# A change to a kernel

A Trainium2 kernel in Tile. Each change is traced through the code before it is run; then its result is given, and at the end why.

## The inputs

From the reference program:

~~~python
kernel_name = 'mk_conv_seq_d2_conv_nchw256_82dc86'
~~~

The reference program's inputs, by name, type and shape:

~~~text
x: float32 [2, 256, 64, 64]
L0_conv_conv_w: float32 [64, 256, 3, 3]
L0_conv_conv_b: float32 [64]
L0_conv_bn_gamma: float32 [64]
L0_conv_bn_beta: float32 [64]
L0_conv_bn_mean: float32 [64]
L0_conv_bn_var: float32 [64]
L0_conv_prelu_w: float32 [1]
L1_conv_g_w: float32 [128, 256]
L1_conv_g_b: float32 [128]
L1_conv_theta_w: float32 [128, 256]
L1_conv_theta_b: float32 [128]
L1_conv_phi_w: float32 [128, 256]
L1_conv_phi_b: float32 [128]
L1_conv_wf_w: float32 [1, 256]
L1_conv_wf_b: float32 [1]
L1_conv_wz_w: float32 [256, 128]
L1_conv_wz_b: float32 [256]
L1_conv_bn_gamma: float32 [256]
L1_conv_bn_beta: float32 [256]
L1_conv_bn_mean: float32 [256]
L1_conv_bn_var: float32 [256]
~~~

## The kernel

This version passes the check below. Parts that the changes do not touch are left out, as marked.

~~~python
from contextlib import ExitStack
import concourse.bass as bass
from concourse import mybir
from concourse.bass import ds, ts
from concourse.masks import make_identity
from concourse._compat import with_exitstack
F32 = mybir.dt.float32
BF16 = mybir.dt.bfloat16
I32 = mybir.dt.int32
U32 = mybir.dt.uint32
I16 = mybir.dt.int16
AF = mybir.ActivationFunctionType
ALU = mybir.AluOpType
AX = mybir.AxisListType
PSUM = bass.MemoryType.PSUM
DRAM = bass.MemoryType.DRAM
P = 128
HW = 64
N = HW * HW
CB = 512
NCB = N // CB
NT = N // P
CT = 2
CR = 64
CI = 128
G = 2
EPS = 1e-5
HALVINGS = 26
# ... lines 29 to 40 stand in the diff
    nc = tc.nc
    with ExitStack() as keep:
        flag = keep.enter_context(tc.tile_pool(name="flag", bufs=1))
        rows_i = flag.tile([1, 1], I32, name="rows_i")
        sparse_path(tc, a, out, rows_i)
        n = nc.values_load(
            rows_i[0:1, 0:1],
            min_val=0,
            max_val=1 << 16,
# ... lines 50 to 56 left out
class Beside:
    def __init__(self):
        self.pieces, self.now = [], 0.0
    def add(self, at, piece):
        self.pieces.append((at + self.now, piece))
        self.pieces.sort(key=lambda p: p[0])
    def step(self, dt):
        self.now += dt
        while self.pieces and self.pieces[0][0] <= self.now:
            self.pieces.pop(0)[1]()
    def rest(self):
        while self.pieces:
            self.pieces.pop(0)[1]()
@with_exitstack
def sparse_path(ctx: ExitStack, tc, a, out, rows_i):
    nc = tc.nc
    x = a["x"]
    B = x.shape[0]
    const = ctx.enter_context(tc.tile_pool(name="const", bufs=1))
    xpool = ctx.enter_context(tc.tile_pool(name="xpool", bufs=1))
    one = ctx.enter_context(tc.tile_pool(name="one", bufs=1))
    room = ctx.enter_context(tc.tile_pool(name="room", bufs=1))
    work = ctx.enter_context(tc.tile_pool(name="work", bufs=2))
    small = ctx.enter_context(tc.tile_pool(name="small", bufs=1))
    dram = ctx.enter_context(tc.tile_pool(name="dram", bufs=1, space=DRAM))
# ... lines 82 to 92 stand in the diff
        xv = x[b].rearrange("(k p) n -> p k n", p=P)
        for r0, r1 in PARTS:
            for kc in range(CT):
                cols = ds(r0 * HW, (r1 - r0) * HW)
                nc.sync.dma_start(out=x_sb[:, kc, cols], in_=xv[:, kc, cols])
        xs.append(x_sb)
    v1 = const.tile([P, 5, CT], F32, name="v1")
    nc.sync.dma_start(out=v1, in_=a["vec1"])
    vci = const.tile([P, 5], F32, name="vci")
    nc.sync.dma_start(out=vci, in_=a["vec_ci"])
    gw_sb = const.tile([P, CT, CG], F32, name="gw_sb")
    nc.sync.dma_start(out=gw_sb[:, :, 0:CI], in_=a["g_wt"].rearrange("(k p) o -> p k o", p=P))
    gb_sb = const.tile([P, CG], F32, name="gb_sb")
    nc.sync.dma_start(out=gb_sb[:, 0:CI], in_=a["g_b"].to_broadcast((P, CI)))
    wz_sb = const.tile([P, CT * P], F32, name="wz_sb")
    nc.sync.dma_start(out=wz_sb, in_=a["wz_wt"])
    tp = room.tile([P, 3, CT * P], F32, name="tp", tag="S6")
# ... lines 110 to 112 left out
    s1 = const.tile([P, CT], F32, name="s1")
    b1 = const.tile([P, CT], F32, name="b1")
    wb = tp[:, 2].rearrange("p (d o) -> p d o", d=2)
    wc = small.tile([P, CT, CI], F32, name="wc", tag="wc")
    def weights():
        nc.vector.tensor_scalar_add(s1, v1[:, 4, :], EPS)
        nc.scalar.activation(s1, s1, AF.Sqrt)
        nc.vector.reciprocal(s1, s1)
        nc.vector.tensor_mul(s1, s1, v1[:, 1, :])
        nc.vector.tensor_sub(b1, v1[:, 0, :], v1[:, 3, :])
        nc.vector.tensor_mul(b1, b1, s1)
        nc.vector.tensor_add(b1, b1, v1[:, 2, :])
        for d in range(2):
            nc.vector.tensor_copy(wb[:, d], vci[:, 2 + d : 3 + d].to_broadcast([P, CI]))
        for kc in range(CT):
            nc.vector.tensor_copy(wc[:, kc], b1[:, kc : kc + 1].to_broadcast([P, CI]))
    def weight_products():
        pw = ps_av.tile([P, 2, CT + 1], F32, name="pw", tag="av")
        for kc in range(CT):
            nc.tensor.matmul(pw[:, 0, kc : kc + 1], lhsT=ph_sb[:, ts(kc, P)], rhs=vci[:, 3:4], start=True, stop=True)
# ... lines 133 to 139 stand in the diff
        pc = ps_av.tile([P, CG], F32, name="pc", tag="av")
        for kc in range(CT):
            nc.tensor.matmul(pc, lhsT=wc[:, kc], rhs=gw_sb[:, kc], start=(kc == 0), stop=(kc == CT - 1))
# ... lines 143 to 149 stand in the diff
            u, v = us[:, 0, kc], us[:, 1, kc]
            nc.vector.tensor_add(v, w5[:, kc, :, 0], w5[:, kc, :, 2])
            nc.vector.tensor_add(u, v, w5[:, kc, :, 1])
            nc.vector.tensor_sub(v, v, w5[:, kc, :, 1])
        nc.vector.tensor_scalar_mul(us, us, 0.5)
    def taps(j, kc, dy):
        return us[:, j - 1, kc, dy] if j in (1, 2) else w5[:, kc, dy, j - j // 2]
    def combine(b, vs, part, engine, edge, between=lambda: None):
        r0, r1 = PARTS[part]
        xe = xs[b].rearrange("p k (h w d) -> p k h w d", w=HH, d=2)[:, :, r0:r1]
        x0, x1 = xe[:, :, :, :, 0], xe[:, :, :, :, 1]
        v = [t[:, :, r0:r1] for t in vs]
# ... lines 162 to 176 left out
    def pairs(b):
        return [room.tile([P, CT, HW, HH], F32, name=f"v{j}_{b}", tag=f"S{j}") for j in range(4)]
    def conv(b, vs, beside, ahead):
        e = room.tile([P, NCB, CB], F32, name=f"e_{b}", tag=f"S{4 + b}")
        R = CB // HW
        for jp in range(NCB // 2):
            ahead(jp)
            ps = ps_sim.tile([P, 4, R * HH], F32, name=f"cv_{b}_{jp}", tag="sim")
            for j in (0, 3, 1, 2):
                for i, (dy, kc) in enumerate((dy, kc) for dy in (1, 0, 2) for kc in range(CT)):
                    for h in range(2):
                        r = R * (2 * jp + h)
                        r0, r1 = max(r, 1 - dy), min(r + R, HW + 1 - dy)
                        nc.tensor.matmul(
                            ps[ts(h, CR), j, (r0 - r) * HH : (r1 - r) * HH],
                            lhsT=taps(j, kc, dy),
                            rhs=vs[j][:, kc, r0 + dy - 1 : r1 + dy - 1],
# ... lines 194 to 196 left out
                    beside.step(0.44)
            c = work.tile([P, 2, R * HH], F32, name=f"c_{b}_{jp}", tag="wa")
            nc.scalar.activation(c[:, 0], ps[:, 1], AF.Identity, bias=b0, scale=s0)
            nc.scalar.activation(c[:, 1], ps[:, 2], AF.Identity, scale=s0)
            y = work.tile([P, R * HH, 2], F32, name=f"y_{b}_{jp}", tag="wb")
# ... lines 202 to 206 left out
            t = work.tile([P, CB], F32, name=f"t_{b}_{jp}", tag="wa")
# ... lines 208 to 212 left out
    def thresholds(b, e, beside):
# ... lines 214 to 217 left out
            ps = ps_sim.tile([P, 2, 4, P], F32, name=f"tr_{b}_{jp}", tag="sim")
# ... lines 219 to 223 left out
            es = work.tile([P, 2, 4, CR], F32, name=f"es_{b}_{jp}", tag="wa")
# ... lines 225 to 227 left out
            sq = work.tile([P, 2, 4, CR], F32, name=f"sq_{b}_{jp}", tag="wb")
# ... lines 229 to 235 left out
        lim = small.tile([P, NT], F32, name=f"lim_{b}", tag="lim", bufs=2)
# ... lines 237 to 239 left out
        ps = ps_sim.tile([P, UN], F32, name=f"{name}_{b}_{q}", tag="sim")
# ... lines 241 to 263 left out
        nc.vector.tensor_tensor(tot, tot, lim.rearrange(two, d=2)[:, :, 0], ALU.is_le)
# ... lines 265 to 272 left out
    def listed(b, et, flag, got, beside, where):
        d = {}
        def counts():
            pp = ps_av.tile([P, 3, P], F32, name=f"pp_{b}", tag="av")
            nc.tensor.matmul(pp[:, 0, 0:NT], lhsT=tri, rhs=flag, start=True, stop=True)
            nc.tensor.matmul(pp[:, 1, 0:NT], lhsT=onesq, rhs=flag, start=True, stop=True)
            nc.tensor.transpose(pp[0:NT, 2], flag, ident)
            run = small.tile([P, NT], F32, name=f"run_{b}", tag="run")
            nc.vector.tensor_tensor_scan(run, onesq[:, 0:NT], pp[:, 1, 0:NT], 0.0, ALU.mult, ALU.add)
            nc.vector.tensor_scalar(left[:, b, 0:1], run[:, NT - 1 : NT], float(KB * P), None, ALU.is_gt)
            pos = small.tile([P, NT], F32, name=f"pos_{b}", tag="pos")
            nc.vector.tensor_sub(pos, run, pp[:, 1, 0:NT])
            nc.vector.tensor_add(pos, pos, pp[:, 0, 0:NT])
            keep = small.tile([NT, P], BF16, name=f"keep_{b}", tag="keep")
            nc.vector.tensor_scalar(keep, pp[0:NT, 2], -1.0, 2.0, ALU.mult, ALU.add)
            hi = small.tile([P, NT], F32, name=f"hi_{b}", tag="hi")
            nc.vector.tensor_scalar(hi, pos, float(P), None, ALU.is_ge)
            for k in range(2, KB):
                nc.vector.scalar_tensor_tensor(hi, pos, float(k * P), hi, ALU.is_ge, ALU.add)
            lo = small.tile([P, NT], F32, name=f"lo_{b}", tag="lo")
            nc.vector.scalar_tensor_tensor(lo, hi, -float(P), pos, ALU.mult, ALU.add)
            off = small.tile([P, NT], F32, name=f"off_{b}", tag="off")
            nc.vector.tensor_scalar(off, flag, -float(2 * N), float(2 * N), ALU.mult, ALU.add)
            nc.vector.tensor_add(lo, lo, off)
            om = room.tile([P, 2, N], BF16, name=f"om_{b}", tag="S6")
            ohl = om[:, 0].rearrange("p (t q) -> p t q", q=P)
            nc.vector.tensor_tensor(
                ohl,
                iota[:, None, :].to_broadcast([P, NT, P]),
                lo[:, :, None].to_broadcast([P, NT, P]),
                ALU.is_equal,
            )
            ohh = small.tile([P, NT, KB], F32, name=f"ohh_{b}", tag="ohh")
            nc.vector.tensor_tensor(
                ohh,
                iota[:, None, 0:KB].to_broadcast([P, NT, KB]),
                hi[:, :, None].to_broadcast([P, NT, KB]),
                ALU.is_equal,
            )
            val = small.tile([P, NT, 3, KB], BF16, name=f"val_{b}", tag="val")
            nc.vector.tensor_mul(val[:, :, 0], ohh, iota[:, 0:NT, None].to_broadcast([P, NT, KB]))
            nc.vector.tensor_scalar(val[:, :, 1], ohh, lane, None, ALU.mult)
            nc.vector.tensor_copy(val[:, :, 2], ohh)
            d.update(ohl=ohl, val=val, keep=keep, mask=om[:, 1])
        def keeping():
            kd = dram.tile([1, N], BF16, name=f"kd_{b}")
            nc.sync.dma_start(out=kd.rearrange("o (t p) -> (o t) p", p=P), in_=d["keep"])
            mask = d["mask"]
            nc.sync.dma_start(out=mask, in_=kd.to_broadcast((P, N)))
            got["mask"] = mask
        def numbers():
            ohl, val = d["ohl"], d["val"]
            pj = ps_av.tile([P, 3, KB], F32, name=f"pj_{b}", tag="av")
            for t in range(NT):
                nc.tensor.matmul(pj, lhsT=ohl[:, t], rhs=val[:, t], start=(t == 0), stop=(t == NT - 1))
            lst = small.tile([P, 3, KB], F32, name=f"lst_{b}", tag="lst")
            nc.vector.tensor_copy(lst, pj)
            row = small.tile([P, KB], F32, name=f"row_{b}", tag="row")
# ... lines 331 to 337 stand in the diff
                nc.gpsimd.indirect_dma_start(out=eb[:, k, 0], out_offset=None, in_=et, in_offset=at)
            for k in range(KB):
                at = bass.IndirectOffsetOnAxis(ap=idx[:, k : k + 1], axis=0)
                nc.gpsimd.indirect_dma_start(
                    out=xb[:, k],
                    out_offset=None,
                    in_=a["xt"].rearrange("b n c -> (b n) c"),
                    in_offset=at,
                    element_offset=b * N * CT * P,
                )
            d.update(lst=lst, xb=xb, eb=eb)
            keeping()
        def columns():
            xb, eb = d["xb"], d["eb"]
            nc.scalar.copy(eb[:, :, 1], eb[:, :, 0])
            pe = ps_av.tile([P, KB, P], F32, name=f"pe_{b}", tag="av")
            for k in range(KB):
                nc.tensor.transpose(pe[:, k], eb[:, k].rearrange("p d c -> p (d c)"), ident)
            ec = one.tile([P, KB, P], F32, name=f"ec_{b}", tag="ec")
            nc.scalar.copy(ec, pe)
            for k in range(KB):
                nc.scalar.mul(xb[:, k], xb[:, k], d["lst"][:, 2, k : k + 1])
            got.update(xb=xb, ec=ec)
        beside.add(where, counts)
        beside.add(where + 11.0, numbers)
        beside.add(where + 28.0, columns)
    def doubled(b, got, beside, at, gap):
        def part(ct, q):
            held = small.tile([P, 1], F32, name=f"held_{b}_{ct}_{q}", tag="held")
            nc.gpsimd.tensor_copy(held, beside.mark)
            xq = xs[b][:, ct, ts(q, UN)]
            nc.gpsimd.tensor_tensor(out=xq, in0=xq, in1=got["mask"][:, ts(q, UN)], op=ALU.mult)
        for q in range(NU):
            for ct in range(CT):
                beside.add(at + (CT * q + ct) * gap, lambda ct=ct, q=q: part(ct, q))
    def rows(b, e, got, beside, pace):
        mq = one.tile([P, KB, NU * 8], F32, name=f"mq_{b}", tag="mq")
        m8 = small.tile([P, KB, 8], F32, name=f"m8_{b}", tag="m8")
        zs = [room.tile([P, N], F32, name=f"z_{b}_{k}", tag=f"S{k}") for k in range(KB)]
        got.update(zs=zs)
        nbs = {}
        def one_unit(k, q):
            ps = unit(b, e, f"rw{k}", lambda h: got["ec"][ts(h, CR), k], q)
            nc.scalar.copy(zs[k][:, ts(q, UN)], ps)
            nc.vector.max(mq[:, k, ts(q, 8)], zs[k][:, ts(q, UN)])
        def threshold(k):
            nc.vector.max(m8[:, k], mq[:, k])
            z8 = small.tile([P, 8], F32, name=f"z8_{b}_{k}", tag="z8", bufs=2)
# ... lines 386 to 389 left out
            tau = small.tile([P, 1], F32, name=f"tau_{b}_{k}", tag="tau", bufs=2)
            nc.vector.tensor_reduce(tau, cs, AX.X, ALU.max)
            nc.vector.tensor_tensor(left[:, b, 1 + k : 2 + k], z8[:, 7:8], tau, ALU.is_gt)
            nb = small.tile([P, 1], F32, name=f"nb_{b}_{k}", tag="nb", bufs=4)
            nc.vector.scalar_tensor_tensor(nb, tau, -1.0, m8[:, k, 0:1], ALU.mult, ALU.subtract)
            nbs[k] = nb
        def relu(k, q):
            z = zs[k][:, ts(q, UN)]
            if q % 2 == 0:
                nc.scalar.activation(z, z, AF.Relu, bias=nbs[k])
            else:
                nc.vector.tensor_scalar(z, z, nbs[k], 0.0, ALU.add, ALU.max)
        for k in range(KB):
            for q in range(NU):
                beside.add((k * NU + q) * pace, lambda k=k, q=q: one_unit(k, q))
            beside.add((k + 1) * NU * pace, lambda k=k: threshold(k))
            for q in range(NU):
                beside.add(((k + 1) * NU + q) * pace + 0.3, lambda k=k, q=q: relu(k, q))
    def attend(b, got, beside):
        xb, zs = got["xb"], got["zs"]
        for j in range(NCB):
            ps = ps_sim.tile([P, CT, CB], F32, name=f"av_{b}_{j}", tag="sim")
            for ct in range(CT):
                for k in range(KB):
                    nc.tensor.matmul(
                        ps[:, ct],
                        lhsT=xb[:, k, ts(ct, P)],
                        rhs=zs[k][:, ts(j, CB)],
                        start=(k == 0),
                        stop=(k == KB - 1),
                    )
                beside.step(3.6)
            for ct in range(CT):
                dst = xs[b][:, ct, ts(j, CB)]
                nc.vector.scalar_tensor_tensor(dst, ps[:, ct], b1[:, ct : ct + 1], dst, ALU.add, ALU.add)
            beside.mark = dst[:, 0:1]
    def project(b, ga, m0, m1):
        ps = ps_av.tile([P, 3, CG], F32, name=f"g_{b}_{m0}", tag="av")
        for m in range(m0, m1):
            for kc in range(CT):
                nc.tensor.matmul(
                    ps[:, m - m0],
                    lhsT=xs[b][:, kc, ts(m, P)],
                    rhs=gw_sb[:, kc, :],
                    start=(kc == 0),
                    stop=(kc == CT - 1),
                )
# ... lines 437 to 456 stand in the diff
                nc.tensor.matmul(d[ct], lhsT=wz_sb[:, ts(ct, P)], rhs=d["yT"], start=True, stop=True)
        def summed():
            for ct in range(CT):
# ... lines 460 to 628 stand in the diff
                for h in range(2):
                    nc.tensor.matmul(
# ... lines 631 to 646 stand in the diff
        nc.gpsimd.tensor_scalar_mul(out, x, f)
    got = [{}, {}]
    beside = Beside()
    v = pairs(0)
    combine(0, v, 0, nc.vector, on_dve, tap_sums)
    s0 = const.tile([P, 1], F32, name="s0")
    b0 = const.tile([P, 1], F32, name="b0")
    nc.vector.tensor_scalar_add(s0, v0[:, 4:5], EPS)
    nc.scalar.activation(s0, s0, AF.Sqrt)
# ... lines 656 to 664 left out
    ident = const.tile([P, P], F32, name="ident")
    make_identity(nc, ident)
    onesq = const.tile([P, P], F32, name="onesq")
    nc.vector.memset(onesq, 1.0)
    tri = const.tile([P, P], F32, name="tri")
    nc.gpsimd.affine_select(
        out=tri, in_=onesq, pattern=[[1, P]], compare_op=ALU.is_gt, fill=0.0, base=0, channel_multiplier=-1
    )
    def counted(name, n, by_partition):
        t = const.tile([P, n], I32, name=f"{name}_i")
# ... lines 675 to 682 left out
    lane = as_f32("lane", counted("lane", 1, True), 1)
    low = const.tile([P, P], F32, name="low")
    nc.gpsimd.affine_select(
        out=low, in_=onesq, pattern=[[-1, P]], compare_op=ALU.is_gt, fill=0.0, base=0, channel_multiplier=1
# ... lines 687 to 690 left out
    left = const.tile([P, B, 1 + KB], F32, name="left")
    last = len(PARTS) - 1
    e0 = conv(0, v, beside, lambda jp: combine(0, v, jp + 1, nc.vector, on_dve) if 0 < jp < last else None)
    beside.rest()
    v = pairs(1)
    t0 = thresholds(0, e0, beside)
    nc.gpsimd.tensor_copy(small.tile([P, 1], F32, name="held", tag="held"), t0[3][:, 0:1])
# ... lines 698 to 702 left out
    flag = survey(0, e0, *t0[1:], beside)
    listed(0, t0[0], flag, got[0], beside, 3.0)
    e1 = conv(1, v, beside, lambda jp: None)
    beside.rest()
    rows(0, e0, got[0], beside, 3.6)
    doubled(0, got[0], beside, 25.0, 8.0)
    t1 = thresholds(1, e1, beside)
    flag = survey(1, e1, *t1[1:], beside)
    beside.rest()
    listed(1, t1[0], flag, got[1], beside, 3.0)
    doubled(1, got[1], beside, 28.0, 6.0)
# ... lines 714 to 729 stand in the diff
        pf, lhsT=onesq[:, 0:1], rhs=left.rearrange("p b k -> p (b k)"), start=True, stop=True
    )
    rows_f = small.tile([1, 1], F32, name="rows_f", tag="rows")
    nc.vector.tensor_reduce(rows_f, pf, AX.X, ALU.add)
    nc.vector.tensor_copy(rows_i, rows_f)
@with_exitstack
def dense_path(
    ctx: ExitStack,
    tc,
    x: bass.AP,
    conv_w: bass.AP,
    vec0: bass.AP,
    g_wt: bass.AP,
    g_b: bass.AP,
    theta_w: bass.AP,
    phi_w: bass.AP,
    vec_ci: bass.AP,
    wz_wt: bass.AP,
    vec1: bass.AP,
    out: bass.AP,
):
    nc = tc.nc
    B = x.shape[0]
    const = ctx.enter_context(tc.tile_pool(name="const", bufs=1))
    xpool = ctx.enter_context(tc.tile_pool(name="xpool", bufs=2))
    one = ctx.enter_context(tc.tile_pool(name="one", bufs=1))
    big = ctx.enter_context(tc.tile_pool(name="big", bufs=4))
    work = ctx.enter_context(tc.tile_pool(name="work", bufs=2))
    small = ctx.enter_context(tc.tile_pool(name="small", bufs=3))
    ps_sim = ctx.enter_context(tc.tile_pool(name="ps_sim", bufs=2, space=PSUM))
    ps_av = ctx.enter_context(tc.tile_pool(name="ps_av", bufs=3, space=PSUM))
    ps_fl = ctx.enter_context(tc.tile_pool(name="ps_fl", bufs=1, space=PSUM))
    w_sb = const.tile([P, CT, 9, 2, CR], F32, name="w_sb")
    for kc in range(CT):
        for d in range(2):
            nc.gpsimd.dma_start(out=w_sb[:, kc, :, d, :], in_=conv_w[ts(kc, P)])
# ... lines 766 to 771 left out
    gw_sb = const.tile([P, CT, CI + 1], F32, name="gw_sb")
    nc.gpsimd.dma_start(out=gw_sb[:, :, 0:CI], in_=g_wt.rearrange("(k p) o -> p k o", p=P))
    gb_sb = const.tile([P, CI + 1], F32, name="gb_sb")
    nc.gpsimd.dma_start(out=gb_sb[:, 0:CI], in_=g_b.to_broadcast((P, CI)))
# ... lines 776 to 779 left out
    wz_sb = const.tile([P, CT * P], F32, name="wz_sb")
# ... lines 781 to 789 left out
    ident = const.tile([P, P], F32, name="ident")
# ... lines 791 to 806 left out
    s1 = const.tile([P, CT], F32, name="s1")
# ... lines 808 to 819 left out
    wa = const.tile([P, CT, P], F32, name="wa")
    for kc in range(CT):
        pw = ps_av.tile([P, CB], F32, name=f"pw_{kc}", tag="av")
        nc.tensor.matmul(pw[:, 0:P], lhsT=th_sb[:, ts(kc, P)], rhs=wtb, start=True, stop=True)
        nc.vector.tensor_copy(wa[:, kc, :], pw[:, 0:P])
        pp = ps_av.tile([P, CB], F32, name=f"pp_{kc}", tag="av")
# ... lines 826 to 831 left out
    def conv(b):
        x4 = xs[b].rearrange("p k (h w) -> p k h w", w=HW)
        e = one.tile([P, N], F32, name=f"e_{b}", tag="e")
        R = CB // HW
        taps = [(1, 1)] + [(dy, dx) for dy in range(3) for dx in range(3) if (dy, dx) != (1, 1)]
        for j in range(NCB):
            ps = ps_av.tile([P, CB], F32, name=f"cv_{b}_{j}", tag="av")
            p3 = ps.rearrange("p (h w) -> p h w", w=HW)
            steps = [(kc, dy, dx) for dy, dx in taps for kc in range(CT)]
            for i, (kc, dy, dx) in enumerate(steps):
                r0, r1 = max(R * j, 1 - dy), min(R * j + R, HW + 1 - dy)
                c0, c1 = max(0, 1 - dx), min(HW, HW + 1 - dx)
# ... lines 844 to 850 left out
            y = work.tile([P, CB], F32, name=f"y_{b}_{j}", tag="wa")
            nc.scalar.activation(y, ps, AF.Identity, bias=b0, scale=s0)
            t = work.tile([P, CB], F32, name=f"t_{b}_{j}", tag="wb")
# ... lines 854 to 859 left out
            ps = ps_av.tile([P, 2, CT, P], F32, name=f"tr_{b}_{i}", tag="av")
# ... lines 861 to 871 left out
            ps = ps_sim.tile([P, 2 * CB], F32, name=f"si_{b}_{i}_{q}", tag="sim")
# ... lines 873 to 911 left out
    def search(b, g, z, ntau):
# ... lines 913 to 918 left out
        def tangent(at, root, f, tag):
            nat = small.tile([P, G], F32, name=f"nat{tag}_{b}_{g}", tag="nat", bufs=1)
            cnt = small.tile([P, G], F32, name=f"cnt{tag}_{b}_{g}", tag="cnt", bufs=1)
# ... lines 922 to 945 left out
    def attend(b, xT, g, p, steps):
        for c in steps:
            ct, j = c % CT, c // CT
            ps = ps_av.tile([P, CB], F32, name=f"av_{b}_{g}_{c}", tag="av")
# ... lines 950 to 957 left out
            dst = xs[b][:, ct, ts(j, CB)]
# ... lines 959 to 987 left out
    def layer1(b):
        x_sb = xs[b]
        ov = out[b].rearrange("(k p) n -> p k n", p=P)
        ga = one.tile([P, NT, CI + 1], F32, name=f"ga_{b}", tag="xT")
        ab = one.tile([P, N], F32, name=f"ab_{b}", tag="e")
        for j in range(NCB):
            ps = ps_av.tile([P, CB], F32, name=f"a_{b}_{j}", tag="av")
# ... lines 995 to 1000 left out
            ps = ps_av.tile([P, CB], F32, name=f"g_{b}_{m}", tag="av")
# ... lines 1002 to 1010 left out
        QB = 2 * CB
        for q in range(N // QB):
            py = ps_sim.tile([P, QB], F32, name=f"py_{b}_{q}", tag="sim")
# ... lines 1014 to 1029 left out
            for h in range(2):
                yT = work.tile([P, CB], F32, name=f"yT_{b}_{q}_{h}", tag="wa")
                nc.scalar.activation(yT, py[:, ts(h, CB)], AF.Identity, scale=1.0 / N)
                for ct in range(CT):
                    pz = ps_av.tile([P, CB], F32, name=f"pz_{b}_{q}_{h}_{ct}", tag="av")
                    nc.tensor.matmul(pz, lhsT=wz_sb[:, ts(ct, P)], rhs=yT, start=True, stop=True)
                    w = work.tile([P, CB], F32, name=f"w_{b}_{q}_{h}_{ct}", tag="wb")
# ... lines 1037 to 1039 left out
                    cols = ds(q * QB + h * CB, CB)
# ... lines 1041 to 1045 left out
def kernel(**inputs):
# ... lines 1047 to 1051 left out
    Bn, C, H, W = a["x"].shape
# ... lines 1053 to 1082 left out
~~~

## The check

Each version is built for the chip and then run in the instruction-level simulator with its race detector on. The run must end, and the outputs must be finite and agree with the reference within bounds. A version can fail by a data race, a semaphore race, a deadlock, NaN or inf, wrong values, a read of memory that it has not written, or a refusal by the build. The simulator fills memory that was never written with NaN and refuses most reads of bytes that still belong to an earlier tile. Tile gives a tile its slot at its first write; tiles of one tag take their slots in the order in which the code first writes them, while other ready work may be reordered; a deadlock over slots is found when the kernel is built. The race detector takes semaphore waits and drains, with what follows from them, as order. Queue order serves between TensorE's matmuls and transposes, except in the row-tile case below; on another engine it does not order a compute instruction's write after an earlier compute instruction's read, whatever the distance. It also counts as data races, when nothing orders them, two engines on one PSUM bank and 32-partition quadrant, reads included; two matmuls from different row tiles of one tiling mode into one bank and quadrant; and two Pool instructions in which different Q7 cores both read or both write the same 16 partitions, the cores being counted from each operand's start partition. A wait on an engine's compute instruction covers its earlier compute instructions. Most reads of SBUF or PSUM bytes last written under another tensor's name are refused, padding included.

## Change 1, to the kernel above

~~~diff
--- before.py
+++ after.py
@@ -29,12 +29,14 @@
 KB = 4
 UN = 2 * CB
 NU = N // UN
+TINY = 2.0**-100
+STEEP = 2.0**40
 SLACK = 2.0**-8
 SLACK_REL = 2.0**-14
-CG = CI + 2
+CG = CI + 3
 CS = 2 * CI + 1
-TW = N // P
-TH = TW // 2
+TH = 16
+NR = 16
 HH = HW // 2
 PARTS = [(0, 17), (17, 33), (33, 49), (49, 64)]
 def both_layers(tc, a, out):
@@ -82,11 +84,13 @@
     ps_sim = ctx.enter_context(tc.tile_pool(name="ps_sim", bufs=3, space=PSUM))
     ps_av = ctx.enter_context(tc.tile_pool(name="ps_av", bufs=2, space=PSUM))
     ctx.enter_context(tc.manual_schedule())
-    w_sb = const.tile([P, CT, 9, CR], F32, name="w_sb")
+    wu = one.tile([P, CT * 15, CR], F32, name="wu", tag="wu")
+    w_sb = wu[:, 0 : CT * 9].rearrange("p (k t) o -> p k t o", k=CT)
     for kc in range(CT):
         nc.scalar.dma_start(out=w_sb[:, kc], in_=a["conv_w"][ts(kc, P)])
     v0 = const.tile([P, 6], F32, name="v0")
     nc.scalar.dma_start(out=v0, in_=a["vec0"])
+    xbs = one.tile([P, B, KB, CT * P], F32, name="xbs", tag="xb")
     xs = []
     for b in range(B):
         x_sb = xpool.tile([P, CT, N], F32, name=f"x_{b}")
@@ -133,7 +137,9 @@
             nc.tensor.matmul(pw[:, 1, kc : kc + 1], lhsT=th_sb[:, ts(kc, P)], rhs=vci[:, 2:3], start=True, stop=True)
         nc.tensor.matmul(pw[:, 0, CT : CT + 1], lhsT=wb[:, 0], rhs=vci[:, 0:1], start=True, stop=False)
         nc.tensor.matmul(pw[:, 0, CT : CT + 1], lhsT=wb[:, 1], rhs=vci[:, 1:2], start=False, stop=True)
-        nc.vector.tensor_copy(gw_sb[:, :, CI:CG], pw[:, :, 0:CT].rearrange("p d k -> p k d"))
+        nc.vector.tensor_copy(gw_sb[:, :, CI], pw[:, 0, 0:CT])
+        nc.vector.tensor_copy(gw_sb[:, :, CI + 1], pw[:, 0, 0:CT])
+        nc.vector.tensor_copy(gw_sb[:, :, CI + 2], pw[:, 1, 0:CT])
         nc.vector.tensor_add(gb_sb[:, CI : CI + 1], pw[:, 0, CT : CT + 1], vci[:, 4:5])
         nc.vector.memset(gb_sb[:, CI + 1 : CG], 0.0)
     def weight_biases():
@@ -143,7 +149,7 @@
         nc.vector.tensor_sub(gb_sb, gb_sb, pc)
     def slot(j, h):
         return j // 2 if j % 2 == h else NCB // 2 + j // 2
-    us = const.tile([P, 2, CT, 3, CR], F32, name="us")
+    us = wu[:, CT * 9 :].rearrange("p (d k y) o -> p d k y o", d=2, k=CT)
     w5 = w_sb.rearrange("p k (y x) o -> p k y x o", x=3)
     def tap_sums():
         for kc in range(CT):
@@ -331,7 +337,7 @@
             nc.vector.scalar_tensor_tensor(row, lst[:, 0], float(P), lst[:, 1], ALU.mult, ALU.add)
             idx = small.tile([P, KB], U32, name=f"idx_{b}", tag="idx")
             nc.vector.tensor_copy(idx, row)
-            xb = one.tile([P, KB, CT * P], F32, name=f"xb_{b}")
+            xb = xbs[:, b]
             eb = work.tile([P, KB, 2, CR], F32, name=f"eb_{b}", tag="wb")
             for k in range(KB):
                 at = bass.IndirectOffsetOnAxis(ap=idx[:, k : k + 1], axis=0)
@@ -437,20 +443,20 @@
         nc.vector.tensor_add(
             ga[:, m0:m1], ps[:, 0 : m1 - m0], gb_sb[:, None, :].to_broadcast([P, m1 - m0, CG])
         )
-    def spread(b, ga, c, dst, t0, nt):
-        pt = ps_av.tile([P, P], F32, name=f"pt_{b}_{c}_{t0}", tag="av")
-        nc.tensor.transpose(pt[0:nt], ga[:, t0 : t0 + nt, c], ident)
-        row = small.tile([NT, P], F32, name=f"row{c}_{b}_{t0}", tag="rowt", bufs=2)
+    def spread(name, column, dst, t0, nt):
+        pt = ps_av.tile([P, P], F32, name=f"pt_{name}_{t0}", tag="av")
+        nc.tensor.transpose(pt[0:nt], column[:, t0 : t0 + nt], ident)
+        row = work.tile([NT, P], F32, name=f"row_{name}_{t0}", tag="wb")
         nc.scalar.copy(row[0:nt], pt[0:nt])
-        rd = dram.tile([1, nt * P], F32, name=f"rd{c}_{b}_{t0}")
+        rd = dram.tile([1, nt * P], F32, name=f"rd_{name}_{t0}")
         nc.sync.dma_start(out=rd.rearrange("o (t p) -> (o t) p", p=P), in_=row[0:nt])
         nc.sync.dma_start(out=dst[:, ds(t0 * P, nt * P)], in_=rd.to_broadcast((P, nt * P)))
-    def finish(b, cols, source, beside, at, gap):
+    def finish(b, cols, scaled, beside, at, gap):
         ov = out[b].rearrange("(k p) n -> p k n", p=P)
         d = {}
-        def scaled():
+        def source():
             d["yT"] = work.tile([P, CB], F32, name=f"yT_{b}_{cols.start}", tag="wa")
-            nc.scalar.activation(d["yT"], source(), AF.Identity, scale=1.0 / N)
+            scaled(d["yT"])
         def product():
             for ct in range(CT):
                 d[ct] = ps_av.tile([P, CB], F32, name=f"pz_{b}_{ct}_{cols.start}", tag="av")
@@ -460,169 +466,169 @@
                 xc = xs[b][:, ct, cols]
                 nc.vector.scalar_tensor_tensor(xc, d[ct], s1[:, ct : ct + 1], xc, ALU.mult, ALU.add)
                 nc.sync.dma_start(out=ov[:, ct, cols], in_=xc)
-        beside.add(at, scaled)
+        beside.add(at, source)
         beside.add(at + gap, product)
         beside.add(at + 2.0 * gap, summed)
-    def by_rank(b, ga, beside):
-        d = {}
-        def start():
-            d["bb"] = room.tile([P, N], F32, name=f"bb_{b}", tag="S4")
-            spread(b, ga, CI, d["bb"], 0, NT)
-            d["na"] = small.tile([P, NT], F32, name=f"na_{b}", tag="na")
-            nc.vector.tensor_scalar_mul(d["na"], ga[:, :, CI + 1], -1.0)
-            d["junk"] = room.tile([P, N], F32, name=f"junk_{b}", tag="S5")
-            d["cnt"] = small.tile([P, NT, 3], F32, name=f"cnt_{b}", tag="cnt")
-            nc.vector.memset(d["cnt"][:, 0], 0.0)
-            d["rank"] = small.tile([P, NT], U32, name=f"rank_{b}", tag="rank")
-            d["sg"] = dram.tile([N, CI + 1], F32, name=f"sg_{b}")
-            d["tb"] = dram.tile([N + 1, CS], F32, name=f"tb_{b}")
-            zero = small.tile([1, CS], F32, name=f"zero_{b}", tag="zero")
+    class Ranked:
+        def __init__(self, b, ga, R, at):
+            self.b, self.ga, self.R, self.at = b, ga, R, at
+            self.key = ga[:, 0:R, CI + 1]
+        def keys(self):
+            b, R, ga = self.b, self.R, self.ga
+            t = small.tile([P, 4, R], F32, name=f"keys_{b}", tag=f"keys{b}")
+            nc.vector.tensor_scalar(t[:, 0], ga[:, 0:R, CI], 0.0, TINY, ALU.abs_max, ALU.is_lt)
+            nc.vector.scalar_tensor_tensor(t[:, 0], t[:, 0], 2.0 * TINY, ga[:, 0:R, CI], ALU.mult, ALU.add)
+            for d, bits in ((1, 3), (2, 1), (3, 2)):
+                nc.vector.tensor_scalar(
+                    t[:, d].bitcast(I32), t[:, 0].bitcast(I32), -4, bits, ALU.bitwise_and, ALU.bitwise_or
+                )
+            nc.vector.tensor_copy(self.key, t[:, 3])
+            self.bound = small.tile([P, 2, R], F32, name=f"bound_{b}", tag=f"bound{b}")
+            nc.vector.tensor_tensor(self.bound[:, 0], t[:, 1], t[:, 2], ALU.min)
+            nc.vector.tensor_tensor(self.bound[:, 1], t[:, 1], t[:, 2], ALU.max)
+            nc.vector.tensor_scalar_mul(self.bound, self.bound, -STEEP)
+            self.kb = self.at("kb", [P, R * P], F32)
+            spread(f"k{b}", self.key, self.kb, 0, R)
+            self.junk = self.at("junk", [P, 2, R * P], BF16)
+            self.cnt = small.tile([P, R, 3], F32, name=f"cnt_{b}", tag=f"cnt{b}")
+            nc.vector.memset(self.cnt[:, 0, 0:1], 0.0)
+            self.rank = small.tile([P, R], U32, name=f"rank_{b}", tag=f"rank{b}")
+            self.sg = dram.tile([R * P, CI + 2], F32, name=f"sg_{b}")
+            self.tb = dram.tile([R * P + 1, CS], F32, name=f"tb_{b}")
+            zero = work.tile([1, CS], F32, name=f"zero_{b}", tag="wb")
             nc.gpsimd.memset(zero, 0.0)
-            nc.sync.dma_start(out=d["tb"][0:1], in_=zero)
-        def rank(t):
-            bb, junk, cnt = d["bb"], d["junk"], d["cnt"]
-            bt = ga[:, t, CI : CI + 1]
-            if t > 0:
-                nc.vector.tensor_scalar(
-                    junk[:, 0 : t * P], bb[:, 0 : t * P], bt, None, ALU.is_ge, ALU.add, accum_out=cnt[:, t, 0:1]
-                )
-            nc.vector.tensor_scalar(
-                junk[:, t * P : N], bb[:, t * P : N], bt, None, ALU.is_gt, ALU.add, accum_out=cnt[:, t, 1:2]
-            )
-            nc.vector.scalar_tensor_tensor(
-                junk[:, ts(t, P)], bb[:, ts(t, P)], bt, low, ALU.is_equal, ALU.mult, accum_out=cnt[:, t, 2:3]
-            )
-            rk = small.tile([P, 1], F32, name=f"rk_{b}_{t}", tag="rk", bufs=2)
-            nc.vector.tensor_reduce(rk, cnt[:, t], AX.X, ALU.add)
-            nc.vector.tensor_copy(d["rank"][:, t : t + 1], rk)
-            nc.gpsimd.indirect_dma_start(
-                out=d["sg"],
-                out_offset=bass.IndirectOffsetOnAxis(ap=d["rank"][:, t : t + 1], axis=0),
-                in_=ga[:, t, 0 : CI + 1],
-                in_offset=None,
-            )
-        def sorted_in():
-            sv = d["sg"].rearrange("(p t) c -> p t c", p=P)
-            d["tab"] = [room.tile([P, TH, CS], F32, name=f"tab_{b}_{h}", tag=f"S{4 + 2 * h}") for h in range(2)]
-            for h in range(2):
-                nc.sync.dma_start(out=d["tab"][h][:, :, 0 : CI + 1], in_=sv[:, ts(h, TH)])
-            nxt = small.tile([P, 1], F32, name=f"nxt_{b}", tag="nxt")
-            nc.vector.memset(nxt, -3.0e38)
-            nc.sync.dma_start(out=nxt[0 : P - 1], in_=sv[1:P, 0, CI : CI + 1])
-            d["nxt"] = nxt
-        def spread_a():
-            d["ab"] = room.tile([P, N], F32, name=f"ab_{b}", tag="S3")
-            spread(b, ga, CI + 1, d["ab"], 0, NT)
-        def products(h):
-            tab = d["tab"][h]
+            nc.sync.dma_start(out=self.tb[0:1], in_=zero)
+            self.a = small.tile([P, 2, NT], F32, name=f"a_{b}", tag=f"a{b}")
+        def turn(self):
+            nc.vector.tensor_copy(self.a[:, 0], self.ga[:, :, CI + 2])
+            nc.vector.tensor_scalar_mul(self.a[:, 1], self.a[:, 0], -1.0)
+        def above(self, t, on_act):
+            kb, cnt = self.kb, self.cnt
+            n = self.R * P
+            for d, (c0, c1) in enumerate(((0, t * P), (t * P, n))):
+                if c0 == c1:
+                    continue
+                if on_act:
+                    nc.scalar.activation(
+                        self.junk[:, 0, c0:c1], kb[:, c0:c1], AF.Sign, scale=STEEP,
+                        bias=self.bound[:, d, t : t + 1], accum_out=cnt[:, t, d : d + 1],
+                    )
+                else:
+                    nc.vector.tensor_scalar(
+                        self.junk[:, 1, c0:c1], kb[:, c0:c1], self.key[:, t : t + 1], None,
+                        (ALU.is_ge, ALU.is_gt)[d], ALU.add, accum_out=cnt[:, t, d : d + 1],
+                    )
+        def place(self, t, nt, on_act):
+            b, cnt = self.b, self.cnt
+            for u in range(t, t + nt):
+                nc.vector.scalar_tensor_tensor(
+                    self.junk[:, 1, ts(u, P)], self.kb[:, ts(u, P)], self.key[:, u : u + 1], low,
+                    ALU.is_equal, ALU.mult, accum_out=cnt[:, u, 2:3],
+                )
+            rk = small.tile([P, nt], F32, name=f"rk_{b}_{t}", tag="rk", bufs=2)
+            nc.vector.tensor_reduce(rk, cnt[:, t : t + nt, 0:2], AX.X, ALU.add)
+            if on_act:
+                nc.vector.tensor_scalar(rk, rk, 0.5, 0.5 * self.R * P, ALU.mult, ALU.add)
+            nc.vector.tensor_tensor(self.rank[:, t : t + nt], rk, cnt[:, t : t + nt, 2], ALU.add)
+            for u in range(t, t + nt):
+                nc.gpsimd.indirect_dma_start(
+                    out=self.sg,
+                    out_offset=bass.IndirectOffsetOnAxis(ap=self.rank[:, u : u + 1], axis=0),
+                    in_=self.ga[:, u, 0 : CI + 2],
+                    in_offset=None,
+                )
+        def load(self):
+            b, R = self.b, self.R
+            sv = self.sg.rearrange("(p t) c -> p t c", p=P)
+            self.tab = [self.at(f"tab{h}", [P, TH, CS], F32) for h in range(R // TH)]
+            for h in range(R // TH):
+                nc.sync.dma_start(out=self.tab[h][:, :, 0 : CI + 2], in_=sv[:, ts(h, TH)])
+            self.nxt = small.tile([P, 1], F32, name=f"nxt_{b}", tag="nxt")
+            nc.vector.memset(self.nxt, -3.0e38)
+            nc.sync.dma_start(out=self.nxt[0 : P - 1], in_=sv[1:P, 0, CI + 1 : CI + 2])
+        def products(self, h):
+            b, R, tab = self.b, self.R, self.tab[h]
             if h == 0:
-                d["kr"] = small.tile([P, TW + 2], F32, name=f"kr_{b}", tag="kr")
-                nc.vector.memset(d["kr"][:, TW : TW + 1], 1.0)
-                nc.vector.tensor_scalar_mul(d["kr"][:, TW + 1 : TW + 2], lane, float(TW))
-            nc.vector.tensor_copy(d["kr"][:, ts(h, TH)], tab[:, :, CI])
+                self.kr = small.tile([P, R + 2], F32, name=f"kr_{b}", tag=f"kr{b}")
+                nc.vector.memset(self.kr[:, R : R + 1], 1.0)
+                nc.vector.tensor_scalar_mul(self.kr[:, R + 1 : R + 2], lane, float(R))
+            nc.vector.tensor_copy(self.kr[:, ts(h, TH)], tab[:, :, CI + 1])
             nc.vector.tensor_mul(
                 tab[:, :, CI + 1 : CS], tab[:, :, 0:CI], tab[:, :, CI : CI + 1].to_broadcast([P, TH, CI])
             )
-        def at(t):
-            return d["tab"][t // TH][:, t % TH]
-        def sums(t0, t1):
+        def sums(self, t0, t1):
+            at = lambda t: self.tab[t // TH][:, t % TH]
             for t in range(max(1, t0), t1):
                 nc.vector.tensor_add(at(t), at(t), at(t - 1))
-        def before():
-            d["po"] = ps_av.tile([P, CB], F32, name=f"po_{b}", tag="av")
-            nc.tensor.matmul(d["po"][:, 0:CS], lhsT=tri, rhs=at(TW - 1), start=True, stop=True)
-            tv = d["tb"][1 : N + 1].rearrange("(p t) c -> p t c", p=P)
-            for h in range(2):
+        def before(self):
+            R = self.R
+            po = ps_av.tile([P, CB], F32, name=f"po_{self.b}", tag="av")
+            nc.tensor.matmul(po[:, 0:CS], lhsT=tri, rhs=self.tab[-1][:, TH - 1], start=True, stop=True)
+            tv = self.tb[1 : R * P + 1].rearrange("(p t) c -> p t c", p=P)
+            for h in range(R // TH):
                 nc.vector.tensor_add(
-                    d["tab"][h], d["tab"][h], d["po"][:, None, 0:CS].to_broadcast([P, TH, CS])
-                )
-                nc.sync.dma_start(out=tv[:, ts(h, TH)], in_=d["tab"][h])
-        def segments():
-            oh = room.tile([P, N], F32, name=f"oh_{b}", tag="S5")
-            lim = small.tile([P, 2], F32, name=f"lims_{b}", tag="lims")
-            nc.vector.tensor_scalar_mul(lim[:, 0:1], d["kr"][:, 0:1], -1.0)
-            nc.vector.tensor_scalar_mul(lim[:, 1:2], d["nxt"], -1.0)
-            nc.vector.tensor_scalar(oh, d["ab"], lim[:, 0:1], None, ALU.is_gt)
-            nc.vector.scalar_tensor_tensor(oh, d["ab"], lim[:, 1:2], oh, ALU.is_le, ALU.mult)
-            d["oh"] = oh
-            d["k"] = small.tile([P, NT], U32, name=f"k_{b}", tag="k")
-        def places(i):
-            pk = ps_av.tile([P, 8, TW + 2], F32, name=f"pk_{b}_{i}", tag="av")
-            for t in range(8):
-                nc.tensor.matmul(
-                    pk[:, t], lhsT=d["oh"][:, ts(8 * i + t, P)], rhs=d["kr"], start=True, stop=True
-                )
-            above = work.tile([P, 8, TW], F32, name=f"above_{b}_{i}", tag="wa")
-            nc.vector.tensor_tensor(
-                above, pk[:, :, 0:TW], d["na"][:, ts(i, 8), None].to_broadcast([P, 8, TW]), ALU.is_gt
+                    self.tab[h], self.tab[h], po[:, None, 0:CS].to_broadcast([P, TH, CS])
+                )
+                nc.sync.dma_start(out=tv[:, ts(h, TH)], in_=self.tab[h])
+        def limits(self):
+            self.lim = small.tile([P, 2], F32, name=f"lims_{self.b}", tag=f"lims{self.b}")
+            nc.vector.tensor_scalar_mul(self.lim[:, 0:1], self.kr[:, 0:1], -1.0)
+            nc.vector.tensor_scalar_mul(self.lim[:, 1:2], self.nxt, -1.0)
+            self.k = small.tile([P, NT], U32, name=f"k_{self.b}", tag=f"k{self.b}")
+        def segments(self, i, ab):
+            self.oh = work.tile([P, CB], F32, name=f"oh_{self.b}_{i}", tag="wb")
+            nc.vector.tensor_scalar(self.oh, ab[:, ts(i, CB)], self.lim[:, 0:1], None, ALU.is_gt)
+            nc.vector.scalar_tensor_tensor(
+                self.oh, ab[:, ts(i, CB)], self.lim[:, 1:2], self.oh, ALU.is_le, ALU.mult
             )
-            kf = small.tile([P, 8], F32, name=f"kf_{b}_{i}", tag="kf")
+        def places(self, i):
+            b, R = self.b, self.R
+            self.pk = ps_av.tile([P, 4, R + 2], F32, name=f"pk_{b}_{i}", tag="av")
+            for t in range(4):
+                nc.tensor.matmul(self.pk[:, t], lhsT=self.oh[:, ts(t, P)], rhs=self.kr, start=True, stop=True)
+        def counts(self, i):
+            b, R, pk = self.b, self.R, self.pk
+            above = work.tile([P, 4, R], F32, name=f"above_{b}_{i}", tag="wa")
+            na = self.a[:, 1, ts(i, 4), None].to_broadcast([P, 4, R])
+            nc.vector.tensor_tensor(above, pk[:, :, 0:R], na, ALU.is_gt)
+            kf = small.tile([P, 4], F32, name=f"kf_{b}_{i}", tag="kf", bufs=2)
             nc.vector.tensor_reduce(kf, above, AX.X, ALU.add)
-            nc.vector.tensor_mul(kf, kf, pk[:, :, TW])
-            nc.vector.tensor_tensor(d["k"][:, ts(i, 8)], kf, pk[:, :, TW + 1], ALU.add)
-        def fetch(t):
+            nc.vector.tensor_mul(kf, kf, pk[:, :, R])
+            nc.vector.tensor_tensor(self.k[:, ts(i, 4)], kf, pk[:, :, R + 1], ALU.add)
+        def fetch(self, t):
             if t == 0:
-                d["r"] = room.tile([P, TH, CS], F32, name=f"r_{b}", tag="S5")
+                self.r = self.at("r", [P, TH, CS], F32)
             nc.gpsimd.indirect_dma_start(
-                out=d["r"][:, t % TH],
+                out=self.r[:, t % TH],
                 out_offset=None,
-                in_=d["tb"],
-                in_offset=bass.IndirectOffsetOnAxis(ap=d["k"][:, t : t + 1], axis=0),
+                in_=self.tb,
+                in_offset=bass.IndirectOffsetOnAxis(ap=self.k[:, t : t + 1], axis=0),
             )
-        def taken(i, at, gap):
+        def taken(self, i, beside, at, gap, rest=None):
+            b, r, d = self.b, self.r, {}
             def lines():
                 for t in range(4 * i, 4 * i + 4):
-                    r = d["r"][:, t % TH]
+                    rt = r[:, t % TH]
                     nc.vector.scalar_tensor_tensor(
-                        r[:, 0:CI], r[:, 0:CI], acol[:, t : t + 1], r[:, CI + 1 : CS], ALU.mult, ALU.add
+                        rt[:, 0:CI], rt[:, 0:CI], self.a[:, 0, t : t + 1], rt[:, CI + 1 : CS], ALU.mult, ALU.add
                     )
             def turned():
-                d[i] = ps_av.tile([P, 4, P], F32, name=f"py_{b}_{i}", tag="av")
+                d["ps"] = ps_av.tile([P, 4, P], F32, name=f"yr_{b}_{i}", tag="av")
                 for t in range(4 * i, 4 * i + 4):
-                    nc.tensor.transpose(d[i][:, t % 4], d["r"][:, t % TH, 0:CI], ident)
+                    nc.tensor.transpose(d["ps"][:, t % 4], r[:, t % TH, 0:CI], ident)
+            def scaled(yT):
+                ps = d["ps"].rearrange("p t c -> p (t c)")
+                if rest is None:
+                    nc.scalar.activation(yT, ps, AF.Identity, scale=1.0 / N)
+                else:
+                    nc.vector.scalar_tensor_tensor(yT, ps, 1.0 / N, rest(i), ALU.mult, ALU.add)
             beside.add(at, lines)
             beside.add(at + gap, turned)
-            finish(b, ds(i * CB, CB), lambda: d[i].rearrange("p t c -> p (t c)"), beside, at + 2.0 * gap, gap)
-        acol = small.tile([P, NT], F32, name=f"acol_{b}", tag="acol")
-        early = 7
-        beside.add(3.6, start)
-        beside.add(4.0, lambda: nc.vector.tensor_copy(acol, ga[:, :, CI + 1]))
-        for t in range(early):
-            beside.add(15.0 + 5.9 * t, lambda t=t: rank(t))
-        t1 = 61.0 + 18.0
-        beside.add(t1, spread_a)
-        for t in range(early, NT):
-            beside.add(t1 + 5.4 * (t - early), lambda t=t: rank(t))
-        t1 += 5.4 * (NT - early) + 2.0
-        beside.add(t1, sorted_in)
-        beside.add(t1 + 9.0, lambda: products(0))
-        beside.add(t1 + 12.0, lambda: products(1))
-        beside.add(t1 + 15.0, segments)
-        for i in range(8):
-            beside.add(t1 + 17.0 + 0.8 * i, lambda i=i: sums(4 * i, 4 * i + 4))
-        for i in range(4):
-            beside.add(t1 + 27.0 + 2.5 * i, lambda i=i: places(i))
-        beside.add(t1 + 28.0, before)
-        t1 += 40.0
-        for t in range(TH):
-            beside.add(t1, lambda t=t: fetch(t))
-        for i in range(8):
-            beside.add(t1 + 8.0 + 5.0 * i, lambda i=i, t1=t1: taken(i, 0.0, 2.5))
-            if i < 4:
-                for t in range(4):
-                    beside.add(t1 + 13.0 + 5.0 * i, lambda t=TH + 4 * i + t: fetch(t))
-    def by_pairs(b, ga, beside):
-        ab = room.tile([P, N], F32, name=f"ab_{b}", tag="S1")
-        for i in range(NU):
-            for m in range(8 * i, 8 * i + 8, 3):
-                project(b, ga, m, min(m + 3, 8 * i + 8))
-                beside.step(1.5)
-            if i > 0:
-                spread(b, ga, CI + 1, ab, 8 * (i - 1), 8)
-        f = room.tile([P, 4, UN], F32, name=f"f_{b}", tag="S2")
+            finish(b, ds(i * CB, CB), scaled, beside, at + 2.0 * gap, gap)
+    def by_pairs(ab, ga, f, rest, beside):
         for q in range(NU):
-            py = ps_sim.tile([P, UN], F32, name=f"py_{b}_{q}", tag="sim")
-            for m in range(NT):
+            py = ps_sim.tile([P, UN], F32, name=f"py_{q}", tag="sim")
+            for m in range(NR, NT):
                 nc.scalar.activation(
                     f[:, m % 4, :], ab[:, ts(q, UN)], AF.Relu, bias=ga[:, m, CI : CI + 1]
                 )
@@ -631,16 +637,11 @@
                         py[:, ts(h, CB)],
                         lhsT=ga[:, m, 0:CI],
                         rhs=f[:, m % 4, ts(h, CB)],
-                        start=(m == 0),
+                        start=(m == NR),
                         stop=(m == NT - 1),
                     )
-                if q == 0 and m == 3:
-                    spread(b, ga, CI + 1, ab, 8 * (NU - 1), 8)
                 beside.step(1.75)
-            for h in range(2):
-                finish(
-                    b, ds(q * UN + h * CB, CB), lambda h=h, py=py: py[:, ts(h, CB)], beside, 5.0 + 12.0 * h, 3.5
-                )
+            nc.scalar.activation(rest()[:, ts(q, UN)], py, AF.Identity, scale=1.0 / N)
     def on_dve(out, x, f):
         nc.vector.tensor_scalar_mul(out, x, f)
     def on_pool(out, x, f):
@@ -714,16 +715,97 @@
     attend(0, got[0], beside)
     beside.rest()
     rows(1, e1, got[1], beside, 1.6)
+    rooms = [
+        {"kb": "S4", "tab0": "S4", "tab1": "S6", "r": "S3", "junk": "S5"},
+        {"kb": "wu", "tab0": "S4", "r": "S6", "junk": "xb"},
+    ]
+    def at(b):
+        def tile(name, shape, dtype):
+            tag = rooms[b][name]
+            return (room if tag[0] == "S" else one).tile(shape, dtype, name=f"{name}_{b}", tag=tag)
+        return tile
     ga0 = room.tile([P, NT, CG], F32, name="ga_0", tag="S6")
+    r0 = Ranked(0, ga0, NT, at(0))
     for m in range(0, NT, 3):
         beside.step(2.4)
         project(0, ga0, m, min(m + 3, NT))
     beside.rest()
-    by_rank(0, ga0, beside)
+    def ranks(r, t0, pace, kinds):
+        t, now = 0, [t0, t0]
+        for on_act in kinds:
+            def go(t=t, on_act=on_act):
+                for u in (t, t + 1):
+                    r.above(u, on_act)
+            beside.add(now[on_act], go)
+            now[on_act] += 2 * pace[on_act]
+            beside.add(now[on_act], lambda t=t, on_act=on_act: r.place(t, 2, on_act))
+            t += 2
+        return max(now)
+    ab = [None, None]
+    def spread_a(b, ga, tag, tiles):
+        if ab[b] is None:
+            ab[b] = room.tile([P, N], F32, name=f"ab_{b}", tag=tag)
+        spread(f"a{b}", ga[:, :, CI + 2], ab[b], *tiles)
+    def chain(r, b, t, places_first, rest=None):
+        H = r.R // TH
+        beside.add(t, r.load)
+        t += 9.0
+        for h in range(H):
+            beside.add(t + 2.5 * h, lambda h=h: r.products(h))
+        t += 2.5 * H
+        beside.add(t, r.limits)
+        def summing(t):
+            for i in range(r.R // 4):
+                beside.add(t + 1.8 * i, lambda i=i: r.sums(4 * i, 4 * i + 4))
+            t += 1.8 * (r.R // 4) + 1.0
+            beside.add(t, r.before)
+            return t + 5.0 * H
+        def placing(t):
+            for i in range(8):
+                beside.add(t + 2.0 * i, lambda i=i: r.segments(i, ab[b]))
+                beside.add(t + 2.0 * i + 1.8, lambda i=i: r.places(i))
+                beside.add(t + 2.0 * i + 3.6, lambda i=i: r.counts(i))
+            return t + 17.0
+        t += 0.2
+        t = summing(placing(t)) + 8.0 if places_first else placing(summing(t))
+        for i in range(4):
+            for u in range(4 * i, 4 * i + 4):
+                beside.add(t + 4.0 * i, lambda u=u: r.fetch(u))
+        t += 10.0
+        for i in range(8):
+            beside.add(t + 4.5 * i, lambda i=i, t=t: r.taken(i, beside, 0.0, 2.5, rest))
+            if i < 4:
+                for u in range(TH + 4 * i, TH + 4 * i + 4):
+                    beside.add(t + 4.5 * i + 2.4, lambda u=u: r.fetch(u))
+    D, A = False, True
+    beside.add(1.0, r0.keys)
+    beside.add(1.2, r0.turn)
+    end = ranks(r0, 12.0, {D: 6.0, A: 4.0}, [A, D, A, A, D, A, D, A, A, D, A, D, A, A, D, A])
+    beside.add(62.0, lambda: spread_a(0, ga0, "S3", (0, NT)))
+    chain(r0, 0, max(end, 62.0 + 26.0), False)
     beside.step(0.0)
     attend(1, got[1], beside)
     ga1 = room.tile([P, NT, CG], F32, name="ga_1", tag="S0")
-    by_pairs(1, ga1, beside)
+    r1 = Ranked(1, ga1, NR, at(1))
+    for m in range(0, NT, 3):
+        project(1, ga1, m, min(m + 3, NT))
+        beside.step(2.6)
+        for i in range(1, NU):
+            if 8 * i <= m < 8 * i + 3:
+                spread_a(1, ga1, "S1", (8 * (i - 1), 8))
+        if NR + 2 <= m < NR + 5:
+            r1.keys()
+    spread_a(1, ga1, "S1", (8 * (NU - 1), 8))
+    beside.add(0.5, r1.turn)
+    f = room.tile([P, 4, UN], F32, name="f", tag="S2")
+    rests = []
+    def rest():
+        if not rests:
+            rests.append(room.tile([P, N], F32, name="rest", tag="S5"))
+        return rests[0]
+    end = ranks(r1, 10.0, {D: 4.0, A: 4.0}, [D, A] * (NR // 4))
+    chain(r1, 1, end, False, lambda i: rest()[:, ts(i, CB)])
+    by_pairs(ab[1], ga1, f, rest, beside)
     beside.rest()
     pf = ps_av.tile([1, B * (1 + KB)], F32, name="pf", tag="av")
     nc.tensor.matmul(
~~~

### Trace

1. Hunks in order.
 - Constants: CG 130 to 131, TH=16, NR=16, and new TINY and STEEP.
 - `wu` holds `w_sb` and `us`; `xbs` holds both `xb`.
 - `weight_products` fills three extra `gw_sb` columns.
 - `spread` takes a column, and its row moves to tag `wb`.
 - `finish` takes a `scaled` callback.
 - `by_rank` becomes class `Ranked`. It uses tags S3 to S6, `wu` and `xb`, PSUM tag `av` (2 slots), and work tags `wa`/`wb` (2 slots each).
 - `by_pairs` covers m=16..31 and writes `rest` (S5).
 - The tail schedules r0 and r1 with `ranks` and `chain`.

2. Columns and space. `gw_sb[:, :, CI]` and `CI+1` get `pw[:,0]`, and `CI+2` gets `pw[:,1]`. `gb_sb[CI+1:CG]` is zeroed before `pc` is subtracted, so every column is written. `project` uses 3·131·4 = 1572 B, inside one 2 KiB bank. `wu` is 30·64·4 = 7680 B, the old 4608+3072; `kb_1` raises that slot to 8192. `junk_1` is 2·2048·2 = 8192 B, equal to `xbs` at 2·4·256·4. Growth is small against the removed `rowt` (1024) and `zero` (1028). Closed.

3. Rank arithmetic. Keys end in low bits 2, and the bounds in 1 and 3. `Sign(STEEP*kb + bound)` is therefore never zero: an ulp at 2^-100 is 2^-123, times 2^40 is still normal. The sum over R·P signs is n₊−n₋, and `0.5` times it plus `0.5*R*P` gives n₊. At t=0 the empty range is skipped and `cnt[:,0,0:1]` is memset. At t=31 both ranges are written. Closed.

4. Slots in `room` and `one`. r0's ranks end at 12+10·8 = 92 on ACT and 84 on DVE, so `load` is at 92, after the last `place` reads `kb_0` (S4) and `ga0` (S6). `ab_0` (S3) is first written at 62, after attend(1) ends at 57.6. `r_0` (S3) is first written at 148.6, after the last `segments` at 145.6. `rest` (S5) is first written at 86.2+28 = 114.2, after `junk_0`'s last use at 92. Closed.

5. Clock for the late pieces, with r0 added at 0. attend(1) steps 16·3.6 = 57.6 and the projections 11·2.6 = 28.6, so r1 is added at 86.2. From there the clock is 86.2+1.75k.
 - r0 chain: 92, 101, 106.2, `before` at 121.6, placing at 131.6, fetch at 148.6, `taken(i)` at 158.6+4.5i.
 - r1: ranks end at 42, `before` at 61.9, placing at 66.9. In absolute time: segments 153.1+2i, places 154.9+2i, counts 156.7+2i.
 r1's placing therefore overlaps r0's `taken`, and both use `av` and `wa`.

6. Does a fetch overwrite `r` too early? `taken(i)` runs at now ≥ T and adds `beside.add(at + gap, turned)` at now+2.5, so at T+2.5 or later. The fetches sit at `t + 4.5 * i + 2.4`, which is T+2.4. For i=0 they are fetch(16..19), writing `r[:, 0..3]`. So the fetch is coded after `lines` and before `turned`. `turned` then transposes raw table rows of tiles 16..19 instead of a·G+H. This holds for i=0..3 in both batches, since r1's T (180.1 to 193.6) also lies before the end of by_pairs at 198.2. Values are wrong for half of the columns; no race arises, as Tile orders the accesses as coded.

7. Slots of `av` and `wa` in the overlap. taken(0), due 158.6, runs at 159.7: turned 162.2, source 164.7, product 167.2, summed 169.7. taken(1), due 163.1, runs at 163.2: turned 165.7, source 168.2, product 170.7. From r1: counts(5) 166.7, places(6) 166.9, counts(6) 168.7. The coded order is:
 turned1 (`yr_0_1`), counts5, places6 (`pk_1_6`), product0 (two `pz`), source1 (`yT` 1), counts6 (`above_1_6`), places7, summed0, product1.

8. Walk at product0. The two `av` slots hold `yr_0_1`, last read by source1, and `pk_1_6`, last read by counts6. The first `pz` waits for source1 on ACT. That one can run: `wa` holds `yT` 0 and a finished `above_1_5`, so `yT` 1 takes the latter's slot. The first `pz` then gets the slot of `yr_0_1`.

9. The second `pz`, in `nc.tensor.matmul(d[ct], ... rhs=d["yT"]...)`, needs the slot of `pk_1_6` or of the first `pz`. `pk_1_6` is freed by counts6, whose first instruction writes `above` (`tag="wa"`). Both `wa` slots are taken: `yT` 0, whose last reader is this second `pz` matmul, and `yT` 1, whose readers are product1's matmuls, later on PE. The first `pz` is freed by `summed` at 169.7, behind counts6 on VectorE, whose queue the Trainium skill calls strict FIFO. So PE waits for DVE's counts6, and counts6 waits for PE: a cycle.

10. Could reordering escape? Only if summed0's ct=0 instruction moved ahead of counts6. The code enters `tc.manual_schedule()`, which suggests the coded order per engine; its body is not printed. If that move were made, step 6 would still give wrong values.

11. Other places. `before`, `segments` and `places` write each operand before its read. The sum into `k` precedes the fetch of that column (counts7 at 149.2 for r0, fetch(28) later). Nothing further is found.

12. Weighing. Two faults stand: the slot cycle among `pz`, `above` and `yT`, and the early fetch into `r`. The cycle is met at build time and so comes first if order is kept; wrong values follow otherwise. Forecast: a deadlock over the `av` and `wa` slots, with wrong values as the alternative.

Verdict before the run: it deadlocks (chance of passing: 4 in 100).

### Result

The version deadlocked.

~~~text
DeadlockException: Deadlock detected!
Tile above_1_6_3921 (needed by I-3922, InstTensorTensor from kernel.py::593) is waiting for a slot of tag 'wa' of pool 'work' (bufs=2); all of that tag's slots are held by yT_0_0_3861, yT_0_512_3912.
Tile pz_0_1_0_3910 (needed by I-3911, InstMatmult from kernel.py::463) is waiting for a slot of tag 'av' of pool 'ps_av' (bufs=2); all of that tag's slots are held by pk_1_6_3900, pz_0_0_0_3908.
If the tiles on a line above must be live at the same time, raise bufs= for their tag or give some of them another tag.
  line 1161, in kernel: with tile.TileContext(nc) as tc:
~~~

## Trying a fix

Steps 7 to 9 hold: `above_1_6_3921` lacks a `wa` slot behind `yT_0_0_3861` and `yT_0_512_3912`; `pz_0_1_0_3910` lacks an `av` slot behind `pk_1_6_3900` and `pz_0_0_0_3908`. Step 6's early fetch at `+ 2.4` is mended too.

~~~diff
--- before.py
+++ after.py
@@ -459,6 +459,7 @@
             scaled(d["yT"])
         def product():
+            pz = ps_sim.tile([P, CT, CB], F32, name=f"pz_{b}_{cols.start}", tag="sim")
             for ct in range(CT):
-                d[ct] = ps_av.tile([P, CB], F32, name=f"pz_{b}_{ct}_{cols.start}", tag="av")
+                d[ct] = pz[:, ct]
                 nc.tensor.matmul(d[ct], lhsT=wz_sb[:, ts(ct, P)], rhs=d["yT"], start=True, stop=True)
         def summed():
@@ -777,5 +778,5 @@
             if i < 4:
                 for u in range(TH + 4 * i, TH + 4 * i + 4):
-                    beside.add(t + 4.5 * i + 2.4, lambda u=u: r.fetch(u))
+                    beside.add(t + 4.5 * i + 5.0, lambda u=u: r.fetch(u))
     D, A = False, True
     beside.add(1.0, r0.keys)
~~~

In `av`, at most two of `yr` and `pk` now overlap. `sim` holds `py` and two `pz`, or three `pz` in the closing `beside.rest()`, exactly its three slots. `turned` comes before T+4.25, so the fetch at T+5.0 follows it and still precedes `taken(i + 4)`. PSUM does not grow. Remaining risks are the SBUF total, which cannot be summed over left-out lines, and wrong values in the new ranking that the deadlock hid. Chance of passing: 73 in 100.

The patched version was refused by the build.

~~~text
DOES NOT COMPILE: (TensorScalarPtr: I-2732)Source Kernel "kernel:"File "kernel.py",line 480 [INTERNAL_ERROR] [NCC_IXCG864] ISA check failed
 6# 0x000055F5325AF59B in bin/walrus_driver
[cut]
~~~

### A second try, on top of the first

The run ends in a new failure: the deadlock text is gone, and a build refusal that it hid shows. The message names TensorScalarPtr I-2732 at line 480, with `NCC_IXCG864`, "ISA check failed"; its tail is cut. Counted from `nc.tensor.matmul(d[ct]` at line 463, with the one line the first patch added, line 480 is the first `nc.vector.tensor_scalar` of `keys`, which the change brought in. It takes `0.0` with `ALU.abs_max`, then `TINY` with `ALU.is_lt`. The message does not name the rejected field. No other printed line uses `abs_max` or `is_lt`, so that pair is the likely cause. A repair must still mark keys nearer zero than `TINY`. `segments` builds such a two-sided mask with `is_gt`, then `is_le` and `mult`, forms this kernel already used before the change.

~~~diff
--- before.py
+++ after.py
@@ -478,5 +478,6 @@
             b, R, ga = self.b, self.R, self.ga
             t = small.tile([P, 4, R], F32, name=f"keys_{b}", tag=f"keys{b}")
-            nc.vector.tensor_scalar(t[:, 0], ga[:, 0:R, CI], 0.0, TINY, ALU.abs_max, ALU.is_lt)
+            nc.vector.tensor_scalar(t[:, 0], ga[:, 0:R, CI], -TINY, None, ALU.is_gt)
+            nc.vector.scalar_tensor_tensor(t[:, 0], ga[:, 0:R, CI], TINY, t[:, 0], ALU.is_le, ALU.mult)
             nc.vector.scalar_tensor_tensor(t[:, 0], t[:, 0], 2.0 * TINY, ga[:, 0:R, CI], ALU.mult, ALU.add)
             for d, bits in ((1, 3), (2, 1), (3, 2)):
~~~

The mask is now 1 for values above -TINY and up to TINY, so adding 2·TINY leaves every magnitude at TINY or more; only exactly TINY is treated differently, and it becomes 3·TINY. No tile or slot is added. The main risk is the next line of `keys`: the bitwise pair with immediates -4 and `bits` occurs nowhere else and may be refused in turn. Wrong values in the ranking have not been ruled out by a run either. Chance of passing: 69 in 100.

The patched version passed the check.

The last run shows that the replaced mask line was the refused one, not whether `abs_max`, `is_lt` or their pairing was at fault. The bitwise pair is not "the next line": the `2.0 * TINY` addition stands between. Both patches cure; `pz` now shares three `sim` slots with `py`, and the fetches are scheduled 2.6 later. The moved fetch was not tested alone, and the patched version was not run on a chip.

## Why change 1 failed

Under the coded order, a piece may wait for a slot only if the slot's last reader can run without that piece. The deadlock breaks this rule across two tags.

Before the change `pz` was in `av` and `above` in `wa` too. There only batch 0 ran `places`, and its four calls (last at `t1 + 34.5`) preceded its `taken` calls (first at `t1 + 48`). `by_pairs` used neither `pk` nor `above`. One call filled `pk` and read it, so no `product` came between; the change moved that read into `counts`, 1.8 later.

The refusal has another rule: a form that Tile accepts must still pass the back end's check of the instruction. The old `by_rank` compared keys with forms that passed, and needed no `TINY` mask.

On a chip. The build stops while the instructions are being ordered, so no program exists and nothing reaches a chip.

The trace in hindsight. The first forecast was right. Steps 7 to 9 decided it: the walk of the clock from 159.7 to 170.7 gave the same four holders and two waiters that the message prints. Step 10 rested on a guess, that `manual_schedule` keeps the coded order; the result bears it out for these instructions. Step 6's second fault, the fetch at T+2.4, was not run by itself; the patched version codes that fetch at T+5.0, after `turned`. The trace did not foresee the back end's refusal of the mask in `keys`, which the deadlock hid: step 3 checked the arithmetic of the keys, not whether the instruction can be built. Step 2 is wrong to call the growth small against the 2052 B removed: the new `keys` and `bound` tiles of the two batches take 1152 B per partition and `kb_1` adds 512 to its slot, before the other doubled tiles. The build that passed shows only that the total still fits.

To carry over. When a change lets timed pieces overlap under a manual schedule, list in coded order which tile holds each slot of every shared tag. For each piece that must wait for a slot, check that the last reader of that slot can run without the waiting piece, following the waits through every tag and engine. A wait for a later piece is harmless where that holds, as for the first `pz` and `source` of `taken(1)`. A deadlock can also hide a later refusal, so check new instruction forms as well.
